# A change to a kernel

A Trainium2 kernel in raw Bass. Each change is traced through the code before it is run; then its result is given, and at the end why.

## The inputs

From the reference program:

~~~python
kernel_name = 'mk_gps_d2_gnn_r8_0c73e1'
~~~

The reference program's inputs, by name, type and shape:

~~~text
x: float32 [6250, 256]
src: int32 [200000]
dst: int32 [200000]
L0_gnn_W: float32 [256, 64]
L0_gnn_b: float32 [64]
L0_gnn_a_src: float32 [4, 64]
L0_gnn_a_dst: float32 [4, 64]
L0_mix_w_qkv: float32 [768, 256, 5]
L0_mix_bn_gamma: float32 [768]
L0_mix_bn_beta: float32 [768]
L0_mix_w_dw: float32 [768, 1, 5]
L0_mix_w_pw: float32 [768, 32, 1]
L0_mix_w_res: float32 [256, 512, 1]
L0_mix_b_res: float32 [256]
L0_ffn_Wg: float32 [256, 8]
L0_ffn_bg: float32 [8]
L0_ffn_bias: float32 [8]
L0_ffn_W1: float32 [8, 256, 512]
L0_ffn_b1: float32 [8, 512]
L0_ffn_W2: float32 [8, 512, 256]
L0_ffn_b2: float32 [8, 256]
L1_gnn_W: float32 [256, 256]
L1_gnn_attn_fc: float32 [4, 128]
L1_gnn_ln_gamma: float32 [256]
L1_gnn_ln_beta: float32 [256]
L1_gnn_ffn_w: float32 [256, 256]
L1_gnn_ffn_b: float32 [256]
L1_mix_Wqkv: float32 [256, 768]
L1_mix_Wproj: float32 [256, 256]
L1_mix_bproj: float32 [256]
L1_mix_ln_g: float32 [256]
L1_mix_ln_b: float32 [256]
L1_mix_Wg1: float32 [256, 64]
L1_mix_bg1: float32 [64]
L1_mix_Wg2: float32 [64, 256]
L1_mix_bg2: float32 [256]
L1_ffn_Wr: float32 [256, 8]
L1_ffn_br: float32 [8]
L1_ffn_W1: float32 [8, 256, 256]
L1_ffn_b1: float32 [8, 256]
L1_ffn_g1: float32 [8, 256]
L1_ffn_be1: float32 [8, 256]
L1_ffn_m1: float32 [8, 256]
L1_ffn_v1: float32 [8, 256]
L1_ffn_W2: float32 [8, 256, 256]
L1_ffn_b2: float32 [8, 256]
L1_ffn_g2: float32 [8, 256]
L1_ffn_be2: float32 [8, 256]
L1_ffn_m2: float32 [8, 256]
L1_ffn_v2: float32 [8, 256]
L1_ffn_Wo: float32 [8, 256, 256]
L1_ffn_bo: float32 [8, 256]
~~~

## The kernel

This version passes the check below. Parts that the changes do not touch are left out, as marked.

~~~python
import math
import numpy as np
import concourse.bass as bass
from concourse import mybir
from contextlib import ExitStack, contextmanager
F32 = mybir.dt.float32
BF16 = mybir.dt.bfloat16
I32 = mybir.dt.int32
U32 = mybir.dt.uint32
ALU = mybir.AluOpType
ACT = mybir.ActivationFunctionType
AX = mybir.AxisListType
ds = bass.ds
P = 128
N = 6250
NT = -(-N // P)
LAST = N - (NT - 1) * P
# ... lines 18 to 21 left out
KT = 8
STEP_RING = 4
# ... lines 24 to 27 left out
D = 256
NTP = NT + NT % 2
NPAD = NTP * P
HALF2 = NTP // 2
# ... lines 32 to 40 left out
    def __init__(self, eng, sem, per=0, turn=None):
        self.eng, self.sem, self.n, self.per, self.turn = eng, sem, 0, per, turn
# ... lines 43 to 68 left out
def stage_constants(nc, g, ctx):
    def sb(name, shape, dt=F32):
        return ctx.enter_context(nc.sbuf_tensor(name, shape, dt))
# ... lines 72 to 74 left out
    g.before = sb("before", [P, P])
# ... lines 76 to 79 left out
    with stage(nc) as own:
        made = own.enter_context(semaphore(nc, "iotas_made"))
        chain = own.enter_context(semaphore(nc, "const_chain"))
        with nc.Block() as block:
            @block.gpsimd
            def _(pool):
                nc.gpsimd.iota(g.iota_row[:, :], pattern=[[1, P]], base=0, channel_multiplier=0,
                               allow_small_or_imprecise_dtypes=True).then_inc(made, 1)
                nc.gpsimd.iota(g.lane[:, :], pattern=[[0, 1]], base=0, channel_multiplier=1,
                               allow_small_or_imprecise_dtypes=True).then_inc(made, 1)
                nc.gpsimd.memset(g.ones[:, :], 1.0).then_inc(made, 1)
            @block.vector
            def _(dve):
                dve.wait_ge(made, 3)
                nc.vector.tensor_scalar(g.ident[:, :], g.iota_row[:, :], g.lane[:, :], None, ALU.is_equal)
                nc.vector.tensor_scalar(g.ident_h[:, :], g.iota_row[:, :], g.lane[:, :], None, ALU.is_equal)
                nc.vector.memset(g.never[:, :], -BIG)
                nc.vector.tensor_scalar(g.before[:, :], g.iota_row[:, :], g.lane[:, :], None, ALU.is_gt)
# ... lines 98 to 104 left out
def stage_sort(nc, g, x, src, dst, ctx, slots_in):
    def sbp(name, shape, dt=F32):
        return ctx.enter_context(nc.sbuf_tensor(name, shape, dt))
# ... lines 108 to 127 left out
    with stage(nc) as own:
        def sb(name, shape, dt=F32):
            return own.enter_context(nc.sbuf_tensor(name, shape, dt))
        def sem(name):
            return own.enter_context(semaphore(nc, name))
# ... lines 133 to 148 left out
        padded = sb("padded", [P, NT, 2], I32)
        pad_key = sb("pad_key", [P, NT, 2], I32)
# ... lines 151 to 153 left out
        ps = own.enter_context(nc.psum_tensor("ps_keys", [P, 4, 512], F32))
# ... lines 155 to 157 left out
        ps_t = own.enter_context(nc.psum_tensor("ps_ends", [P, 512], F32))
        ps_b = own.enter_context(nc.psum_tensor("ps_pairs", [P, 2, 512], F32))
        cleared, loaded, iotas, counted = sem("last_cleared"), sem("edges_loaded"), sem("sort_iotas"), sem("blocks_counted")
# ... lines 161 to 166 stand in the diff
        turned = [sem("low_turned"), sem("high_turned")]
        kept = [sem("low_kept"), sem("high_kept")]
        at = [0, 0]
# ... lines 170 to 172 left out
        with nc.Block() as block:
            @block.sync
            def _(sp):
                sp.wait_ge(cleared, 2)
                sp.dma_start(srcs[:, 0:EC], src[0:EC * P].rearrange("(p j) -> p j", p=P)).then_inc(loaded, 16)
                sp.dma_start(dsts[:, 0:EC], dst[0:EC * P].rearrange("(p j) -> p j", p=P)).then_inc(loaded, 16)
                sp.dma_start(srcs[0:ER, EC:EJ], src[EC * P:E].rearrange("(p j) -> p j", j=1)).then_inc(loaded, 16)
                sp.dma_start(dsts[0:ER, EC:EJ], dst[EC * P:E].rearrange("(p j) -> p j", j=1)).then_inc(loaded, 16)
# ... lines 181 to 190 stand in the diff
                    sp.dma_start(g.row_list.rearrange("i (k n) -> (i k) n", n=P)[g0 * P:g1 * P, :].rearrange("(q p) n -> p q n", p=P),
                                 rows_t[:, g0:g1, :]).then_inc(list_out, 16)
                sp.wait_ge(list_out, 16 * len(LISTS))
            @block.gpsimd
            def _(pool):
                nc.gpsimd.iota(edge_of[:, :], pattern=[[-P, NT]], base=1 - P, channel_multiplier=0,
                               allow_small_or_imprecise_dtypes=True).then_inc(iotas, 1)
                nc.gpsimd.iota(lane_i[:, :], pattern=[[0, 1]], base=0, channel_multiplier=1).then_inc(iotas, 1)
                nc.gpsimd.iota(pad_no[:, :, :], pattern=[[0, NT], [P, 2]], base=0, channel_multiplier=1,
                               allow_small_or_imprecise_dtypes=True).then_inc(iotas, 1)
                nc.gpsimd.iota(padded[:, :, :], pattern=[[1, NT], [0, 2]], base=0, channel_multiplier=0).then_inc(iotas, 1)
# ... lines 202 to 207 stand in the diff
                act.wait_ge(loaded, 64)
                act.wait_ge(signed, 1)
                for b in range(NT):
# ... lines 211 to 215 left out
                for n, (what, k, _) in enumerate(steps):
                    for h in range(2):
                        to = keys[now[h]]
                        for c, (g0, g1) in enumerate(CHUNKS[h]):
                            lo, hi = g0 * P, g1 * P
                            act.wait_ge(turned[h], 2 * n + c + 1)
                            of = ps[:, 2 * h + c, 0:hi - lo]
# ... lines 223 to 268 left out
            def _(dve):
# ... lines 270 to 273 left out
                def exchange(of, to, lo, hi, bit):
                    step, n = 1 << bit, hi - lo
                    whole = n // (2 * step) * (2 * step)
# ... lines 277 to 316 left out
                def finish(h):
                    phase[h] += 1
                    dve.sem_inc(done[h], 1)
                def ready(h):
# ... lines 321 to 329 left out
                nc.vector.memset(dsts[:, EC:EJ], NPAD - 1).then_inc(cleared, 1)
# ... lines 331 to 364 left out
                for k in range(8, TOP + 1):
                    if k == TOP:
                        ready(0)
                        ready(1)
                        of, to = keys[now[0]], keys[1 - now[0]]
# ... lines 370 to 385 left out
                of, other = keys[now[0]][:, :].bitcast(I32), keys[1 - now[0]][:, :].bitcast(I32)
# ... lines 387 to 397 left out
def stage_aggregate(nc, g, tag, table, width, shared, rows, row_list, acc, top, guest):
    STEPS = TILES // KT
    TURNS = STEPS // STEP_RING
# ... lines 401 to 405 left out
    with stage(nc) as own:
        def sb(name, shape, dt=F32):
            return own.enter_context(nc.sbuf_tensor(name + tag, shape, dt))
        def sem(name):
            return own.enter_context(semaphore(nc, name + tag))
        got = sb("got", [P, STEP_RING, KT, width])
# ... lines 412 to 433 left out
        summed, added, chain, cleared = sem("summed"), sem("added"), sem("z_chain"), sem("acc_cleared")
# ... lines 435 to 437 left out
        block = own.enter_context(nc.Block())
# ... lines 439 to 446 left out
        def all_turns(eng, one_turn):
# ... lines 448 to 475 left out
        def _(sp):
            def load(turn, r, first):
                i = turn * STEP_RING + r
                if not (first and r < SPREAD_RING):
                    sp.wait_ge(hot_t_ready, i - (SPREAD_RING - 1))
                sp.dma_start(spread[:, r % SPREAD_RING, :], row_list[ds(i, 1), :].to_broadcast([P, KT * P])).then_inc(spread_in[r % SPREAD_RING], 16)
            def one_turn(turn, first, last):
                for r in range(STEP_RING):
                    load(turn, r, first)
                    guest.load(sp, turn, r)
            all_turns(sp, one_turn)
# ... lines 487 to 547 left out
        def _(dve):
# ... lines 549 to 625 left out
            def score_parts():
                link = Chain(dve, parted)
                of = rows[:, :].rearrange("p (t c) -> p t c", c=8)
# ... lines 629 to 651 left out
def stage_lower(nc, g, tag, acc):
    with stage(nc) as own:
        low = own.enter_context(nc.sbuf_tensor("low" + tag, [P, NT, 4], F32))
        chain = own.enter_context(semaphore(nc, "lower_chain" + tag))
        with nc.Block() as block:
            @block.vector
            def _(dve):
                link = Chain(dve, chain)
                sums = acc[:, :].rearrange("p (t w) -> p t w", w=AW)[:, 0:NT, 256:AW]
                bounds = g.rows[:, :].rearrange("p (t c) -> p t c", c=8)[:, 0:NT, 4:8]
                link(nc.vector.tensor_scalar(low[:, :, :], sums, LEAST, LOWER, ALU.is_lt, ALU.mult))
                nc.vector.tensor_tensor(bounds, bounds, low[:, :, :], ALU.subtract)
def aggregate_passes(nc, g, tag, table, width, shared, acc, top, guest):
    _, passes = nc.values_load_multi_w_load_instructions(g.passes[0:1, 0:1], min_val=1, max_val=MOST_PASSES)
# ... lines 666 to 670 left out
def stage_ln_stats(nc, g, tag, eps=1e-5, source=None):
# ... lines 672 to 675 left out
    with stage(nc) as own:
        def sem(name):
            return own.enter_context(semaphore(nc, name + tag))
        stats = own.enter_context(nc.sbuf_tensor("stats" + tag, [P, NTP * 6], F32))
        sd = own.enter_context(nc.sbuf_tensor("sd" + tag, [P, NTP], F32))
        got, spread, chain, rooted = sem("stat_got"), sem("spread"), sem("stat_chain"), sem("rooted")
# ... lines 682 to 701 left out
            def _(act):
                act.wait_ge(spread, 1)
                nc.scalar.activation(sd[:, :], sd[:, :], ACT.Sqrt).then_inc(rooted, 1)
def stage_l0_gnn_table(nc, g, w, w_t, b, a_src, a_dst, table):
    with stage(nc) as own:
        def sb(name, shape, dt=F32):
            return own.enter_context(nc.sbuf_tensor(name, shape, dt))
        def sem(name):
            return own.enter_context(semaphore(nc, name))
# ... lines 711 to 717 left out
        bias = sb("bias_bc", [P, 72])
# ... lines 719 to 727 left out
        row = sb("row0", [P, NTP, 72])
# ... lines 729 to 733 left out
        loaded, chain, prepared, biased = sem("w0_loaded"), sem("f0_chain"), sem("w0_prepared"), sem("b0_ready")
# ... lines 735 to 780 left out
            def _(pool):
                pool.wait_ge(maxes, 1)
                nc.gpsimd.partition_all_reduce(allmax[:, :], colmax[:, :], P, bass.bass_isa.ReduceOp.max).then_inc(reduced, 1)
# ... lines 784 to 889 left out
        def sb(name, shape, dt=F32):
            return own.enter_context(nc.sbuf_tensor(name, shape, dt))
        def sem(name):
            return own.enter_context(semaphore(nc, name))
# ... lines 894 to 899 left out
        loaded, made, seen, chain, root = sem("wq_loaded"), sem("bn_h"), sem("bn_seen"), sem("bn_chain"), sem("bn_root")
        laid, bd0 = sem("mix_laid"), sem("bd_zero")
        own.enter_context(nc.allow_non_contiguous_dma(reason="per channel columns"))
# ... lines 903 to 920 left out
            def _(pool):
                nc.gpsimd.memset(bd[:, :, :], 0.0).then_inc(bd0, 1)
# ... lines 923 to 938 left out
            def _(act):
                act.wait_ge(root, 1)
                nc.scalar.activation(tmp[:, :], tmp[:, :], ACT.Sqrt).then_inc(root, 1)
# ... lines 942 to 962 left out
class BallMix:
# ... lines 964 to 969 left out
    def enter(self, own):
        nc = self.nc
        def sb(name, shape, dt=F32):
            return own.enter_context(nc.sbuf_tensor(name, shape, dt))
        def sem(name):
            return own.enter_context(semaphore(nc, name))
        self.xin = sb("mix_xin", [P, 2, P])
# ... lines 977 to 991 left out
        self.banks = own.enter_context(nc.psum_tensor("ps_mix", [P, 3, 512], F32))
# ... lines 993 to 1005 left out
    def load(self, sp, turn, r):
        if r == 0 and self.has(turn):
            if self.later_than(turn, 1):
                sp.wait_ge(self.h_made, turn * 2)
            sp.dma_start(self.xin[:, :, :], self.mix.f_t[ds(turn, 1), :, :, :].rearrange("o p c n -> (o p) c n")).then_inc(self.x_in, 16)
    def tensor(self, pe, turn, r):
        nc, A, B, C = self.nc, self.banks[:, 0, :], self.banks[:, 1, :], self.banks[:, 2, :]
# ... lines 1013 to 1151 left out
def stage_l0_join(nc, g, x, mix, acc):
# ... lines 1153 to 1155 left out
    with stage(nc) as own:
        def sem(name):
            return own.enter_context(semaphore(nc, name))
        def sb(name, shape):
            return own.enter_context(nc.sbuf_tensor(name, shape, F32))
# ... lines 1161 to 1166 left out
        ft_ready, sq, edge, back, told = sem("ft_ready"), sem("ft_sq"), sem("x_edge"), sem("x_back"), sem("x_told")
        with nc.Block() as block:
            @block.sync
            def _(sp):
                half = NT // 2
                sp.dma_start(x2[:, 0:half, :], x[0:half * P, :].rearrange("(t p) d -> p t d", p=P)).then_inc(back, 16)
                sp.dma_start(x2[:, half:NT - 1, :], x[half * P:(NT - 1) * P, :].rearrange("(t p) d -> p t d", p=P)).then_inc(back, 16)
                sp.wait_ge(edge, 1)
                sp.dma_start(x2[0:LAST, NT - 1, :], x[(NT - 1) * P:N, :]).then_inc(back, 16)
# ... lines 1176 to 1218 left out
SUP = 7
SW = SUP * P
HW = SW // 2
SUPS = NT // SUP
EXPERTS = 8
assert SUPS * SUP == NT and HW <= 512
def stage_turn(nc, g, tag, fill, width, out=None, table=None, source=None, keep_xt=True, gate=None):
# ... lines 1226 to 1229 left out
    with stage(nc) as own:
        def sb(name, shape, dt=F32):
            return own.enter_context(nc.sbuf_tensor(name + tag, shape, dt))
        def sem(name):
            return own.enter_context(semaphore(nc, name + tag))
# ... lines 1235 to 1237 left out
        bias = sb("bias_bc", [P, width])
        fill(own, wl, bias)
        xs = sb("xs", [P, 2, D])
        st = sb("st", [P, 2, 2, P])
        row = sb("row", [P, 2, width])
# ... lines 1243 to 1249 left out
        with nc.Block() as block:
            if table is not None:
                @block.sync
                def _(sp):
                    def put(turn, r):
# ... lines 1255 to 1321 left out
            def _(dve):
# ... lines 1323 to 1328 left out
                def finish(turn, r, first):
                    i = turn * 2 + r
                    dve.wait_ge(rowed, i + 1)
                    if table is None and out is None:
                        nc.vector.tensor_tensor(row[:, r, :], ps_r[:, r, 0:width], bias[:, :], ALU.add).then_inc(row_ready, 1)
                        dve.wait_ge(row_ready, i + 1)
                        xr = g.x[:, ds(i, 1), :].rearrange("p t d -> p (t d)")
# ... lines 1336 to 1375 left out
def load_wide(nc, own, tag, pairs, biases=(), bias=None):
    loaded = own.enter_context(semaphore(nc, "wide_loaded" + tag))
    chain = own.enter_context(semaphore(nc, "wide_chain" + tag))
    parts = [own.enter_context(nc.sbuf_tensor(f"wide_part{k}" + tag, [P, b.shape[0]], F32)) for k, b in enumerate(biases)]
    with nc.allow_non_contiguous_dma(reason="columns of weights"), nc.Block() as block:
        @block.sync
        def _(sp):
            for to, of in pairs:
                sp.dma_start(to, of).then_inc(loaded, 16)
            for to, of in zip(parts, biases):
                sp.dma_start(to[:, :], of.rearrange("(o n) -> o n", o=1).to_broadcast([P, of.shape[0]])).then_inc(loaded, 16)
            sp.wait_ge(loaded, 16 * (len(pairs) + len(parts)))
# ... lines 1388 to 1398 left out
def stage_softmax8(nc, g, comb):
    with stage(nc) as own:
        m = own.enter_context(nc.sbuf_tensor("m_soft", [P, NTP], F32))
        chain = own.enter_context(semaphore(nc, "soft_chain"))
# ... lines 1403 to 1416 left out
            def _(act):
                act.wait_ge(dif, 1)
                nc.scalar.activation(lg, lg, ACT.Exp).then_inc(exped, 1)
class ExpertBias:
    def __init__(self, nc, g, own, tag, comb, b_out):
        self.nc, self.g, self.comb, self.b_out = nc, g, comb, b_out
# ... lines 1423 to 1427 left out
        self.zeroed, self.loaded, self.turned, self.staged, self.made, self.added = (
            own.enter_context(semaphore(nc, n + tag)) for n in ("bo_zero", "bo_in", "c_turned", "c_staged", "cb_made", "cb_added"))
    def load(self, sp):
        sp.wait_ge(self.zeroed, 1)
        for q in range(4):
            for v in range(4):
                at = 32 * q + 8 * v
                sp.dma_start(self.bo[at:at + 8, v, :], self.b_out).then_inc(self.loaded, 16)
        sp.wait_ge(self.loaded, 256)
# ... lines 1437 to 1442 left out
    def make(self, pe):
        nc = self.nc
        for k in range(self.groups):
            n = min(P, NTP * 8 - k * P)
            nc.tensor.transpose(self.ps_t[0:n, k * P:(k + 1) * P], self.comb[:, k * P:k * P + n], self.g.ident[:, :]).then_inc(self.turned, 1)
        pe.wait_ge(self.staged, 2)
        pe.wait_ge(self.loaded, 256)
        for j in range(HALF2):
            if j >= 2:
                pe.wait_ge(self.added, j - 1)
# ... lines 1453 to 1462 left out
    def add(self, dve, j, bank):
        dve.wait_ge(self.made, j + 1)
        two = self.g.x[:, ds(2 * j, 2), :]
        self.nc.vector.tensor_tensor(two, two, self.ps_b[:, bank, :].rearrange("p (t d) -> p t d", t=2), ALU.add).then_inc(self.added, 1)
def stage_expert_bias(nc, g, tag, comb, b_out):
    with stage(nc) as own:
        bias = ExpertBias(nc, g, own, tag, comb, b_out)
        with nc.Block() as block:
            @block.sync
            def _(sp):
                bias.load(sp)
            @block.scalar
            def _(act):
                bias.keep(act)
            @block.tensor
            def _(pe):
                bias.make(pe)
            @block.vector
            def _(dve):
                bias.clear()
                for j in range(HALF2):
                    bias.add(dve, j, j % 2)
SLOT_TILES = -(-((2 * N + EXPERTS * (P - 1)) // P) // 4) * 4
WIDE_E = 512
def stage_route(nc, g, comb):
    with stage(nc) as own:
        def sb(name, shape, dt=F32):
            return own.enter_context(nc.sbuf_tensor(name, shape, dt))
        def sem(name):
            return own.enter_context(semaphore(nc, name))
# ... lines 1493 to 1496 left out
        at = sb("at8", [P, NTP])
# ... lines 1498 to 1504 left out
        base = sb("base8", [P, 8])
# ... lines 1506 to 1516 left out
        with nc.Block() as block:
            @block.gpsimd
            def _(pool):
                nc.gpsimd.iota(tile_no[:, :], pattern=[[1, SLOT_TILES]], base=0, channel_multiplier=0,
                               allow_small_or_imprecise_dtypes=True).then_inc(iotas, 1)
            @block.scalar
            def _(act):
                act.wait_ge(dif, 1)
                nc.scalar.activation(m[1], m[1], ACT.Exp).then_inc(exped, 1)
            @block.tensor
            def _(pe):
# ... lines 1528 to 1533 left out
                nc.tensor.matmul(ps_b[:, 0:SLOT_TILES], g.ones[0:8, :], past[:, :], start=True, stop=True).then_inc(tiles_of, 1)
            @block.vector
            def _(dve):
                link = Chain(dve, chain)
                link(nc.vector.tensor_scalar(back8[:, :], g.iota_row[:, 0:8], -1.0, 8.0, ALU.mult, ALU.add))
                for k in range(2):
                    link(nc.vector.tensor_reduce(m[k], lg, AX.X, ALU.max))
                    link(nc.vector.tensor_tensor(eq[:, :, :], lg, wide(m[k]), ALU.is_equal))
                    back = back8[:, :].unsqueeze(1).to_broadcast([P, NTP, 8])
# ... lines 1543 to 1547 left out
                nc.vector.tensor_tensor(m[1], m[1], m[0], ALU.subtract).then_inc(dif, 1)
# ... lines 1549 to 1555 left out
                dve.sem_inc(counted, 1)
# ... lines 1557 to 1561 left out
                dve.sem_inc(ends, 1)
# ... lines 1563 to 1576 left out
                nc.vector.tensor_scalar(g.tile_expert[:, :], ps_b[0:1, 0:SLOT_TILES], float(EXPERTS - 1), None, ALU.min)
# ... lines 1578 to 1584 left out
def stage_send(nc, g, w1, b1, w2, slots_in):
    RING = 4
    TURNS = (NT - 1) // RING
    assert TURNS * RING == NT - 1
# ... lines 1589 to 1595 stand in the diff
        with nc.Block() as block:
            @block.sync
            def _(sp):
                for e in range(EXPERTS):
                    sp.dma_start(g.w1s[:, e * 2:e * 2 + 2, :], w1[e].rearrange("(c p) n -> p c n", p=P)).then_inc(weights, 16)
                    sp.dma_start(g.w2s[:, e * 4:e * 4 + 4, :], w2[e].rearrange("(c p) n -> p c n", p=P)).then_inc(weights, 16)
                    sp.dma_start(g.b1s[:, e, :], b1[e:e + 1, :].to_broadcast([P, WIDE_E])).then_inc(weights, 16)
                sp.wait_ge(weights, 16 * 3 * EXPERTS)
                for r in range(RING):
                    sp.wait_ge(sent[r], 32 * TURNS + (32 if r == 0 else 0))
            @block.vector
            def _(dve):
                def row(turn, r, first):
                    t = turn * RING + r
# ... lines 1610 to 1617 stand in the diff
                    for r in range(RING):
                        row(turn, r, False)
# ... lines 1620 to 1636 stand in the diff
    with stage(nc) as own:
        def sb(name, shape, dt=F32):
            return own.enter_context(nc.sbuf_tensor(name, shape, dt))
        def sem(name):
# ... lines 1641 to 1653 stand in the diff
        def later(turn, r, by):
            return turn + (r + by) // RING, (r + by) % RING
        def all_turns(eng, steps):
            def one(turn, first, last):
# ... lines 1658 to 1665 left out
            one(0, True, False)
            with eng.Fori(1, TURNS - 1) as turn:
                one(turn, False, False)
            one(TURNS - 1, False, True)
# ... lines 1670 to 1673 left out
        with nc.Block() as block:
            @block.sync
            def _(sp):
                def load(turn, r, new, first):
# ... lines 1678 to 1692 stand in the diff
            def _(pe):
                def turn_x(turn, r, new, first):
                    j = turn * RING + r
                    pe.wait_ge(loaded[r], turn * 16 + 16)
                    if not new:
                        pe.wait_ge(x_kept, j - 1)
                    for c in range(2):
                        last = nc.tensor.transpose(ps_x[:, r % 2, c * P:(c + 1) * P], xin[:, r, c * P:(c + 1) * P], g.ident[:, :])
                    last.then_inc(x_turned, 1)
                def widen(turn, r, new, first):
# ... lines 1703 to 1705 left out
                    if not new:
# ... lines 1707 to 1748 left out
            def _(dve):
                def bias(turn, r, new, first):
# ... lines 1751 to 1753 left out
                    if not new:
# ... lines 1755 to 1757 left out
                def keep_y(turn, r, new, first):
                    j = turn * RING + r
                    dve.wait_ge(y_made, j + 1)
                    if not first:
# ... lines 1762 to 1830 stand in the diff
            return own.enter_context(nc.sbuf_tensor(name, shape, dt))
        def sem(name):
            return own.enter_context(semaphore(nc, name))
# ... lines 1834 to 1842 left out
        zero, loaded, made, biased, wide = sem("a1_zero"), sem("l1_loaded"), sem("a1_made"), sem("b1_made"), sem("bet_spread")
        with nc.allow_non_contiguous_dma(reason="columns of weights"), nc.Block() as block:
            @block.sync
            def _(sp):
# ... lines 1847 to 1851 left out
                sp.dma_start(bg[:, :], bg1.rearrange("(o n) -> o n", o=1).to_broadcast([P, 64])).then_inc(loaded, 16)
                sp.wait_ge(zero, 1)
                for h in range(4):
                    at = 64 * (h % 2)
                    sp.dma_start(a[at:at + 64, h // 2, h:h + 1], attn[h:h + 1, 64:128].rearrange("o d -> d o")).then_inc(loaded, 16)
                    sp.dma_start(a[at:at + 64, h // 2, 4 + h:5 + h], attn[h:h + 1, 0:64].rearrange("o d -> d o")).then_inc(loaded, 16)
# ... lines 1858 to 1870 left out
            def _(dve):
# ... lines 1872 to 1874 left out
                for c in range(2):
                    nc.vector.tensor_copy(bet_w[:, c, :], bet[:, c:c + 1].to_broadcast([P, P])).then_inc(wide, 1)
# ... lines 1877 to 1882 left out
def fill_folded(nc, gamma, beta, w, b):
    def fill(own, wl, bias):
        def sb(name, shape, dt=F32):
            return own.enter_context(nc.sbuf_tensor(name, shape, dt))
        def sem(name):
            return own.enter_context(semaphore(nc, name))
# ... lines 1889 to 1894 left out
        loaded, biased, wide = sem("f_loaded"), sem("f_biased"), sem("f_spread")
        with nc.allow_non_contiguous_dma(reason="columns of weights"), nc.Block() as block:
            @block.sync
            def _(sp):
                sp.dma_start(raw[:, :, :], w.rearrange("(c p) n -> p c n", p=P)).then_inc(loaded, 16)
                sp.dma_start(gam[:, :], gamma.rearrange("(c p) -> p c", p=P)).then_inc(loaded, 16)
                sp.dma_start(bet[:, :], beta.rearrange("(c p) -> p c", p=P)).then_inc(loaded, 16)
                sp.dma_start(bb[:, :], b.rearrange("(o n) -> o n", o=1).to_broadcast([P, D])).then_inc(loaded, 16)
                sp.wait_ge(loaded, 64)
            @block.tensor
            def _(pe):
                pe.wait_ge(loaded, 64)
                pe.wait_ge(wide, 2)
                for c in range(2):
                    last = nc.tensor.matmul(psb[:, 0:D], bet_w[:, c, :], raw[:, c, :], start=(c == 0), stop=(c == 1))
                last.then_inc(biased, 1)
            @block.vector
            def _(dve):
                dve.wait_ge(loaded, 64)
                for c in range(2):
                    nc.vector.tensor_copy(bet_w[:, c, :], bet[:, c:c + 1].to_broadcast([P, P])).then_inc(wide, 1)
                    nc.vector.tensor_scalar(wl[:, c, :], raw[:, c, :], gam[:, c:c + 1], None, ALU.mult)
                dve.wait_ge(biased, 1)
                nc.vector.tensor_tensor(bias[:, :], psb[:, 0:D], bb[:, :], ALU.add)
    return fill
def stage_second_norm(nc, g, rstd2):
    with stage(nc) as own:
        chain, rooted = own.enter_context(semaphore(nc, "n2_chain")), own.enter_context(semaphore(nc, "n2_root"))
        with nc.Block() as block:
            @block.vector
            def _(dve):
                link = Chain(dve, chain)
                link(nc.vector.tensor_tensor(rstd2[:, :], g.rstd[:, :], g.rstd[:, :], ALU.mult))
                link(nc.vector.tensor_tensor(rstd2[:, :], rstd2[:, :], g.var[:, :], ALU.mult))
                link(nc.vector.tensor_scalar(rstd2[:, :], rstd2[:, :], 1e-5, None, ALU.add))
                dve.wait_ge(rooted, 1)
                link(nc.vector.reciprocal(rstd2[:, :], rstd2[:, :]))
            @block.scalar
            def _(act):
                act.wait_ge(chain, 3)
                nc.scalar.activation(rstd2[:, :], rstd2[:, :], ACT.Sqrt).then_inc(rooted, 1)
def stage_l1_peaks(nc, g, mix, hg, w_qkv, wq_t, b_proj):
# ... lines 1937 to 1940 left out
    with stage(nc) as own:
        def sb(name, shape, dt=F32):
            return own.enter_context(nc.sbuf_tensor(name, shape, dt))
        def sem(name):
            return own.enter_context(semaphore(nc, name))
# ... lines 1946 to 1951 left out
        loaded, made, seen, wide, spread = sem("mix_loaded"), sem("k_made"), sem("k_seen"), sem("k_wide"), sem("k_spread")
        chain, gelued, biased, kept, masked, lowered = sem("k_chain"), sem("gelued"), sem("x_biased"), sem("mix_kept"), sem("masked"), sem("k_lowered")
        with nc.allow_non_contiguous_dma(reason="row of bias"), nc.Block() as block:
            @block.sync
            def _(sp):
                sp.dma_start(wkv[:, :, :], w_qkv[:, D:3 * D].rearrange("(c p) n -> p c n", p=P)).then_inc(loaded, 16)
                sp.dma_start(wqt[:, :, :], wq_t.rearrange("(c p) n -> p c n", p=P)).then_inc(loaded, 16)
                sp.dma_start(bp[:, :], b_proj.rearrange("(o n) -> o n", o=1).to_broadcast([P, D])).then_inc(loaded, 16)
# ... lines 1960 to 1970 left out
            def _(act):
                nc.scalar.activation(hg[:, :], hg[:, :], ACT.Gelu).then_inc(gelued, 1)
# ... lines 1973 to 1992 left out
            def _(dve):
# ... lines 1994 to 2002 left out
                nc.vector.tensor_tensor(g.x[:, :, :], g.x[:, :, :], bp[:, :].unsqueeze(1).to_broadcast([P, NTP, D]), ALU.add).then_inc(biased, 1)
# ... lines 2004 to 2012 left out
class GateMix:
# ... lines 2014 to 2019 left out
    def enter(self, own):
        nc = self.nc
        def sb(name, shape, dt=F32):
            return own.enter_context(nc.sbuf_tensor(name, shape, dt))
        def sem(name):
            return own.enter_context(semaphore(nc, name))
        self.xin = sb("gate_xin", [P, 2, 2, P])
# ... lines 2027 to 2036 left out
        self.banks = own.enter_context(nc.psum_tensor("ps_gate_mix", [P, 4, 512], F32))
        self.x_in, self.kv_made, self.kv_kept, self.used = sem("gm_x_in"), sem("gm_kv_made"), sem("gm_kv_kept"), sem("gm_used")
# ... lines 2039 to 2052 left out
    def out_tile(self, turn, r, behind=0):
# ... lines 2054 to 2061 left out
    def load(self, sp, turn, r):
# ... lines 2063 to 2207 left out
def stage_l1_messages(nc, g, acc, top, table):
    with stage(nc) as own:
        def sb(name, shape, dt=F32):
            return own.enter_context(nc.sbuf_tensor(name, shape, dt))
        def sem(name):
            return own.enter_context(semaphore(nc, name))
# ... lines 2214 to 2221 left out
        with nc.Block() as block:
            @block.sync
            def _(sp):
                for s in range(SUPS):
                    if s >= 2:
                        sp.wait_ge(wh_used, s - 1)
                    sp.dma_start(wh[:, s % 2, :, :], table[s * SW:(s + 1) * SW, 0:D].rearrange("(t p) d -> p t d", p=P)).then_inc(wh_in[s % 2], 16)
            @block.gpsimd
            def _(pool):
                pool.wait_ge(peak, 1)
                nc.gpsimd.partition_all_reduce(ga[:, :], gm[:, :], P, bass.bass_isa.ReduceOp.max).then_inc(reduced, 1)
            @block.scalar
            def _(act):
                act.wait_ge(low, 1)
                nc.scalar.activation(ex[:, :, :], ex[:, :, :], ACT.Exp).then_inc(exped, 1)
# ... lines 2237 to 2254 left out
def stage_ffn(nc, g, comb, w1, w2, wo, bn1, bn2):
    EPS = 0.001
    with stage(nc) as own:
        def sb(name, shape, dt=F32):
            return own.enter_context(nc.sbuf_tensor(name, shape, dt))
        def sem(name):
            return own.enter_context(semaphore(nc, name))
# ... lines 2262 to 2272 left out
        p_in, root, ready, chain = sem("bn_in"), sem("bnf_root"), sem("bnf_ready"), sem("bnf_chain")
        h_made, h_ready, y_made, y_used, o_own = sem("hf_made"), sem("hf_ready"), sem("yf_made"), sem("yf_used"), sem("own_ready")
        with nc.Block() as block:
            @block.sync
            def _(sp):
# ... lines 2278 to 2282 left out
                def load(pair, par):
                    for k in range(3):
                        for c in range(2):
                            sp.dma_start(ws[:, par, k, c, :], views[k][ds((pair * 2 + par) * 2 + c, 1), :, :].rearrange("o p n -> (o p) n"))\
                              .then_inc(w_in[par], 16)
# ... lines 2288 to 2294 left out
            def _(pe):
# ... lines 2296 to 2306 left out
                def step(pair, par, s, ahead):
# ... lines 2308 to 2312 left out
                    for k in range(SUP):
                        pe.wait_ge(y_used, q * SUP + (k + 1))
# ... lines 2315 to 2336 left out
            def _(act):
                act.wait_ge(chain, 1)
                nc.scalar.activation(scale[:, :, :], scale[:, :, :], ACT.Sqrt).then_inc(root, 1)
                act.sem_inc(h_ready, 4)
                act.wait_ge(ready, 2)
                def step(pair, par, s, first):
                    q = (pair * 2 + par) * SUPS + s
                    for l, h in enumerate((h1, h2)):
                        if l == 1 and not first:
                            act.wait_ge(y_made, q * SUP)
# ... lines 2347 to 2372 left out
            def _(dve):
# ... lines 2374 to 2379 left out
                dve.sem_inc(ready, 1)
                link(nc.vector.tensor_tensor(shift[:, :, :], par_in[:, :, 0, :], par_in[:, :, 3, :], ALU.subtract))
                link(nc.vector.tensor_tensor(shift[:, :, :], shift[:, :, :], scale[:, :, :], ALU.mult))
                nc.vector.tensor_tensor(shift[:, :, :], shift[:, :, :], par_in[:, :, 2, :], ALU.add).then_inc(ready, 1)
                dve.sem_inc(y_used, 3)
                def step(pair, par, s):
                    q = (pair * 2 + par) * SUPS + s
                    for k in range(SUP):
                        dve.wait_ge(y_made, q * SUP + (k + 1))
                        dve.wait_ge(y_used, q * SUP + (k + 2))
                        t = s * SUP + k
                        xr = g.x[:, ds(t, 1), :].rearrange("p t d -> p (t d)")
                        nc.vector.scalar_tensor_tensor(xr, ps_y[:, k % 4, 0:D], comb[:, ds(t * 8 + pair * 2 + par, 1)], xr,
                                                       ALU.mult, ALU.add).then_inc(y_used, 1)
                with dve.Fori(0, EXPERTS // 2) as pair:
                    for par in range(2):
                        with dve.Fori(0, SUPS) as s:
                            step(pair, par, s)
def build_all(nc, A, out):
    table0 = nc.dram_tensor("table0", [NPAD, 68], F32).ap()
    ball_rows = nc.dram_tensor("ball_rows", [NTP, P, 2, P], F32).ap()
# ... lines 2401 to 2408 stand in the diff
        g.row_list = nc.dram_tensor("row_list", [TILES // KT, KT * P], BF16).ap()
        stage_constants(nc, g, ctx)
        g.rows = ctx.enter_context(nc.sbuf_tensor("rows", [P, NTP * 8], F32))
        g.top = ctx.enter_context(nc.sbuf_tensor("top", [P, KT, 4], F32))
        g.x = ctx.enter_context(nc.sbuf_tensor("x_res", [P, NTP, D], F32))
        g.mean = ctx.enter_context(nc.sbuf_tensor("ln_mean", [P, NTP], F32))
        g.rstd = ctx.enter_context(nc.sbuf_tensor("ln_rstd", [P, NTP], F32))
        g.var = ctx.enter_context(nc.sbuf_tensor("ln_var", [P, NTP], F32))
        stage_sort(nc, g, A["x"], A["src"], A["dst"], ctx, slots_in)
        with ExitStack() as mid:
# ... lines 2419 to 2430 left out
            with ExitStack() as own:
                acc = own.enter_context(nc.sbuf_tensor("acc0", [P, NTP * AW], F32))
                aggregate_passes(nc, g, "_0", table0, 68, True, acc, g.top, BallMix(nc, g, mix))
                stage_l0_join(nc, g, A["x"], mix, acc)
        with ExitStack() as own:
# ... lines 2436 to 2438 left out
            g.share = own.enter_context(nc.sbuf_tensor("share", [P, 2, NTP], F32))
            g.slot = own.enter_context(nc.sbuf_tensor("slot", [P, 2, NTP], U32))
            g.tile_expert = own.enter_context(nc.sbuf_tensor("tile_expert", [1, SLOT_TILES], I32))
            comb = own.enter_context(nc.sbuf_tensor("comb0", [P, NTP * 8], F32))
            stage_ln_stats(nc, g, "_1")
            def fill(own, wl, bias):
                load_wide(nc, own, "_1", [(wl[:, :, :], A["L0_ffn_Wg"].rearrange("(c p) n -> p c n", p=P))],
                          [A["L0_ffn_bg"], A["L0_ffn_bias"]], bias)
# ... lines 2447 to 2454 stand in the diff
            mix = Space()
            mix.f_t, mix.x_t, mix.h_t = ball_rows, x_rows, hidden_rows
            mix.w_qkv, mix.wq_t, mix.k_low = A["L1_mix_Wqkv"], A["L1_mix_Wq_t"], k_low
            mix.w_proj, mix.wg2, mix.bg2 = A["L1_mix_Wproj"], A["L1_mix_Wg2"], A["L1_mix_bg2"]
            mix.wkv, mix.wqt, mix.small, mix.mask = sbm("wkv", [P, 2, 512]), sbm("wqt", [P, 2, D]), sbm("wg2", [65, D]), sbm("head_mask", [P, P])
            with ExitStack() as own:
                g.xt = own.enter_context(nc.sbuf_tensor("xt2", [P, 2, NPAD], F32))
# ... lines 2462 to 2465 left out
                stage_turn(nc, g, "_2", fill_l1(nc, A["L1_gnn_W"], A["L1_gnn_W_t"], A["L1_gnn_attn_fc"], A["L1_mix_ln_g"], A["L1_mix_ln_b"],
                                                A["L1_mix_Wg1"], A["L1_mix_bg1"]), 328, table=table1, gate=(hg, rstd2))
                stage_l1_peaks(nc, g, mix, hg, A["L1_mix_Wqkv"], A["L1_mix_Wq_t"], A["L1_mix_bproj"])
# ... lines 2469 to 2477 left out
        with ExitStack() as own:
            g.xt = own.enter_context(nc.sbuf_tensor("xt3", [P, 2, NPAD], F32))
            comb = own.enter_context(nc.sbuf_tensor("comb1", [P, NTP * 8], F32))
# ... lines 2481 to 2490 left out
        with nc.Block() as block:
            @block.sync
            def _(sp):
                sp.dma_start(out[0:(NT - 1) * P, :].rearrange("(t p) d -> p t d", p=P), g.x[:, 0:NT - 1, :]).then_inc(saved, 16)
                sp.dma_start(out[(NT - 1) * P:N, :], g.x[0:LAST, NT - 1, :]).then_inc(saved, 16)
                sp.wait_ge(saved, 32)
# ... lines 2497 to 2522 left out
~~~

## The check

Each version is built for the chip and then run in the instruction-level simulator with its race detector on. The run must end, and the outputs must be finite and agree with the reference within bounds. A version can fail by a data race, a semaphore race, a deadlock, NaN or inf, wrong values, a read of memory that it has not written, or a refusal by the build. The simulator fills memory that was never written with NaN and refuses most reads of bytes that still belong to an earlier tile.

## Change 1, to the kernel above

~~~diff
--- before.py
+++ after.py
@@ -161,6 +161,7 @@
         sums, ends, ends_t, past_ready, blocks_of = sem("count_sums"), sem("ends_made"), sem("ends_turned"), sem("past_ready"), sem("pair_blocks")
         chain, signed = sem("sort_chain"), sem("lane_signed")
         nought = sb("nought", [P, D])
+        blank_row = sb("blank_row", [P, SLOT_TILES], I32)
         nought_made, slots_clear = sem("nought_made"), sem("slots_clear")
         x_blank, x_loaded = sem("x_blank"), sem("x_loaded")
         done = [sem("low_phase_done"), sem("high_phase_done")]
@@ -181,10 +182,12 @@
                 sp.dma_start(g.x[:, 0:NT - 1, :], x[0:(NT - 1) * P, :].rearrange("(t p) d -> p t d", p=P)).then_inc(x_loaded, 16)
                 sp.wait_ge(x_blank, 1)
                 sp.dma_start(g.x[0:LAST, NT - 1, :], x[(NT - 1) * P:N, :]).then_inc(x_loaded, 16)
-                sp.wait_ge(nought_made, 1)
-                sp.dma_start(slots_in.rearrange("(t p) d -> p t d", p=P),
-                             nought[:, :].unsqueeze(1).to_broadcast([P, slots_in.shape[0] // P, D])).then_inc(slots_clear, 16)
-                sp.wait_ge(slots_clear, 16)
+                sp.wait_ge(nought_made, 2)
+                slot_rows = slots_in.rearrange("(t p) d -> p t d", p=P)
+                sp.dma_start(slot_rows[:, :, 0:D], nought[:, :].unsqueeze(1).to_broadcast([P, SLOT_TILES, D])).then_inc(slots_clear, 16)
+                with nc.allow_non_contiguous_dma(reason="one word of each row"):
+                    sp.dma_start(slot_rows[:, :, D:D + 1].bitcast(I32), blank_row[:, :].unsqueeze(2)).then_inc(slots_clear, 16)
+                sp.wait_ge(slots_clear, 32)
                 sp.wait_ge(x_loaded, 32)
                 for c, (g0, g1) in enumerate(LISTS):
                     sp.wait_ge(list_kept, c + 1)
@@ -202,6 +205,7 @@
                 nc.gpsimd.iota(pair_no[:, :], pattern=[[1, PAIRS]], base=0, channel_multiplier=0,
                                allow_small_or_imprecise_dtypes=True).then_inc(iotas, 1)
                 nc.gpsimd.memset(nought[:, :], 0.0).then_inc(nought_made, 1)
+                nc.gpsimd.iota(blank_row[:, :], pattern=[[P, SLOT_TILES]], base=2 * NPAD, channel_multiplier=1).then_inc(nought_made, 1)
                 nc.gpsimd.memset(g.x[:, NT - 1:NTP, :], 0.0).then_inc(x_blank, 1)
             @block.scalar
             def _(act):
@@ -1589,7 +1593,9 @@
     with stage(nc) as own:
         def sem(name):
             return own.enter_context(semaphore(nc, name))
-        xn = own.enter_context(nc.sbuf_tensor("xn_send", [P, RING, D], F32))
+        xn = own.enter_context(nc.sbuf_tensor("xn_send", [P, RING, 2, D + 1], F32))
+        home = own.enter_context(nc.sbuf_tensor("home_row", [P, NTP, 2], I32))
+        homes = sem("homes_made")
         st = own.enter_context(nc.sbuf_tensor("slot_send", [P, RING, 2], U32))
         ready, weights = sem("row_to_send"), sem("expert_weights_in")
         sent = [sem(f"row_sent{r}") for r in range(RING)]
@@ -1610,8 +1616,11 @@
                     if not first:
                         dve.wait_ge(sent[r], turn * 32)
                     nc.vector.tensor_copy(st[:, r, :].unsqueeze(2), g.slot[:, :, ds(t, 1)]).then_inc(ready, 1)
-                    nc.vector.tensor_scalar(xn[:, r, :], g.x[:, ds(t, 1), :].rearrange("p t d -> p (t d)"),
-                                            g.mean[:, ds(t, 1)], g.rstd[:, ds(t, 1)], ALU.subtract, ALU.mult).then_inc(ready, 1)
+                    nc.vector.tensor_copy(xn[:, r, :, D:D + 1].bitcast(I32), home[:, ds(t, 1), :].rearrange("p t k -> p k t")).then_inc(ready, 1)
+                    for k in range(2):
+                        nc.vector.tensor_scalar(xn[:, r, k, 0:D], g.x[:, ds(t, 1), :].rearrange("p t d -> p (t d)"),
+                                                g.mean[:, ds(t, 1)], g.rstd[:, ds(t, 1)], ALU.subtract, ALU.mult).then_inc(ready, 1)
+                dve.wait_ge(homes, 1)
                 for r in range(RING):
                     row(0, r, True)
                 with dve.Fori(1, TURNS) as turn:
@@ -1620,17 +1629,18 @@
                 row(TURNS, 0, False)
             @block.gpsimd
             def _(pool):
+                nc.gpsimd.iota(home[:, :, :], pattern=[[P, NTP], [NPAD, 2]], base=0, channel_multiplier=1).then_inc(homes, 1)
                 def send(turn, r, lanes):
-                    pool.wait_ge(ready, turn * (2 * RING) + (2 * r + 2))
+                    pool.wait_ge(ready, turn * (4 * RING) + (4 * r + 4))
                     pool.nop(nofuse=True)
                     for k in range(2):
                         pool.indirect_dma_start(slots_in, bass.IndirectOffsetOnAxis(ap=st[0:lanes, r, k:k + 1], axis=0),
-                                                xn[0:lanes, r, :], None).then_inc(sent[r], 16)
+                                                xn[0:lanes, r, k, :], None).then_inc(sent[r], 16)
                 with pool.Fori(0, TURNS) as turn:
                     for r in range(RING):
                         send(turn, r, P)
                 send(TURNS, 0, LAST)
-def stage_experts(nc, g, slots_in, slots_out):
+def stage_experts(nc, g, slots_in, y_rows):
     RING = 4
     TURNS = SLOT_TILES // RING
     PE_, DVE_ = mybir.EngineType.PE, mybir.EngineType.DVE
@@ -1641,13 +1651,15 @@
             return own.enter_context(semaphore(nc, name))
         def pb(name):
             return own.enter_context(nc.psum_tensor(name, [P, 2, 512], F32))
-        xin = sb("xin_e", [P, RING, D])
+        xin = sb("xin_e", [P, RING, D + 1])
+        home = sb("home_e", [P, RING, 1], U32)
         xt = sb("xt_e", [P, 2, 2, P])
         h = sb("h_e", [P, 2, WIDE_E])
         ht = sb("ht_e", [P, 2, 4, P])
         y = sb("y_e", [P, RING, D])
         ps_x, ps_h, ps_ht, ps_y = pb("ps_xe"), pb("ps_he"), pb("ps_hte"), pb("ps_ye")
         loaded = [sem(f"x_in{r}") for r in range(RING)]
+        home_kept = sem("home_kept_e")
         out = [sem(f"y_out{r}") for r in range(RING)]
         x_turned, x_kept, h_made, h_ready = sem("x_turned_e"), sem("x_kept_e"), sem("h_made_e"), sem("h_ready_e")
         h_turned, ht_ready, y_made, y_kept = sem("h_turned_e"), sem("ht_ready_e"), sem("y_made_e"), sem("y_kept_e")
@@ -1678,15 +1690,25 @@
                     j = turn * RING + r
                     if not first:
                         sp.wait_ge(x_turned, j - (RING - 1))
+                        sp.wait_ge(home_kept, j - (RING - 1))
                     sp.dma_start(xin[:, r, :], slots_in[ds(j * P, P), :]).then_inc(loaded[r], 16)
                 all_turns(sp, [(0, load)])
             @block.gpsimd
             def _(pool):
+                def keep_home(turn, r, new, first):
+                    pool.wait_ge(loaded[r], turn * 16 + 16)
+                    if not first:
+                        pool.wait_ge(out[r], turn * 16)
+                    pool.nop(nofuse=True)
+                    nc.gpsimd.tensor_copy(home[:, r, :], xin[:, r, D:D + 1].bitcast(U32)).then_inc(home_kept, 1)
                 def put(turn, r, new, first):
                     j = turn * RING + r
+                    pool.wait_ge(home_kept, j + 1)
                     pool.wait_ge(y_kept, j + 1)
-                    pool.dma_start(slots_out[ds(j * P, P), :], y[:, r, :]).then_inc(out[r], 16)
-                all_turns(pool, [(0, put)])
+                    pool.nop(nofuse=True)
+                    pool.indirect_dma_start(y_rows, bass.IndirectOffsetOnAxis(ap=home[:, r, :], axis=0),
+                                            y[:, r, :], None).then_inc(out[r], 16)
+                all_turns(pool, [(2, keep_home), (0, put)])
                 for r in range(RING):
                     pool.wait_ge(out[r], 16 * TURNS)
             @block.tensor
@@ -1762,69 +1784,60 @@
                         dve.wait_ge(out[r], turn * 16)
                     nc.vector.tensor_copy(y[:, r, :], ps_y[:, r % 2, 0:D]).then_inc(y_kept, 1)
                 all_turns(dve, [(2, bias), (0, keep_y)])
-def stage_collect(nc, g, comb, b2, slots_out):
-    RING = 4
-    TURNS = (NT - 1) // RING
+def stage_collect(nc, g, comb, b2, y_rows):
     with stage(nc) as own:
         def sem(name):
             return own.enter_context(semaphore(nc, name))
-        got = own.enter_context(nc.sbuf_tensor("got_y", [P, RING, 2, D], F32))
-        st = own.enter_context(nc.sbuf_tensor("slot_back", [P, RING, 2], U32))
+        got = own.enter_context(nc.sbuf_tensor("got_y", [P, 2, 2, SUP, D], F32))
         bias = ExpertBias(nc, g, own, "_1", comb, b2)
-        ready, added = sem("slots_ready"), sem("y_added")
-        back = [sem(f"y_back{r}") for r in range(RING)]
+        added, used = sem("y_added"), sem("y_used")
+        back = [sem("y_back0"), sem("y_back1")]
         with nc.Block() as block:
             @block.sync
             def _(sp):
+                def load(s):
+                    if s >= 2:
+                        sp.wait_ge(used, s - 1)
+                    whole = SUP - 1 if s == SUPS - 1 else SUP
+                    for k in range(2):
+                        at = k * NPAD + s * SW
+                        sp.dma_start(got[:, s % 2, k, 0:whole, :], y_rows[at:at + whole * P, :].rearrange("(t p) d -> p t d", p=P))\
+                            .then_inc(back[s % 2], 16)
+                        if whole < SUP:
+                            sp.dma_start(got[0:LAST, s % 2, k, whole, :], y_rows[at + whole * P:at + whole * P + LAST, :]).then_inc(back[s % 2], 16)
+                load(0)
+                load(1)
                 bias.load(sp)
+                for s in range(2, SUPS):
+                    load(s)
             @block.scalar
             def _(act):
                 bias.keep(act)
             @block.tensor
             def _(pe):
                 bias.make(pe)
-            @block.gpsimd
-            def _(pool):
-                def fetch(turn, r, lanes):
-                    pool.wait_ge(ready, turn * RING + (r + 1))
-                    pool.nop(nofuse=True)
-                    for k in range(2):
-                        pool.indirect_dma_start(got[0:lanes, r, k, :], None, slots_out,
-                                                bass.IndirectOffsetOnAxis(ap=st[0:lanes, r, k:k + 1], axis=0)).then_inc(back[r], 16)
-                with pool.Fori(0, TURNS) as turn:
-                    for r in range(RING):
-                        fetch(turn, r, P)
-                fetch(TURNS, 0, LAST)
             @block.vector
             def _(dve):
-                def slots(turn, r):
-                    nc.vector.tensor_copy(st[:, r, :].unsqueeze(2), g.slot[:, :, ds(turn * RING + r, 1)]).then_inc(ready, 1)
-                def add(turn, r, lanes):
-                    t = turn * RING + r
-                    dve.wait_ge(back[r], turn * 32 + 32)
-                    xr = g.x[0:lanes, ds(t, 1), :].rearrange("p t d -> p (t d)")
+                def add(t):
+                    s, lanes = t // SUP, LAST if t == NT - 1 else P
                     for k in range(2):
-                        nc.vector.scalar_tensor_tensor(xr, got[0:lanes, r, k, :], g.share[0:lanes, k, ds(t, 1)], xr,
-                                                       ALU.mult, ALU.add).then_inc(added, 1)
-                        dve.wait_ge(added, t * 2 + (k + 1))
+                        if k == 1 or t >= 1:
+                            dve.wait_ge(added, 2 * t + k)
+                        last = nc.vector.scalar_tensor_tensor(g.x[0:lanes, t, :], got[0:lanes, s % 2, k, t % SUP, :], g.share[0:lanes, k, t:t + 1],
+                                                              g.x[0:lanes, t, :], ALU.mult, ALU.add)
+                        last.then_inc(added, 1)
                 bias.clear()
-                for r in range(RING):
-                    slots(0, r)
-                with dve.Fori(0, TURNS - 1) as turn:
-                    for r in range(RING):
-                        add(turn, r, P)
-                        slots(turn + 1, r)
-                        if r % 2:
-                            bias.add(dve, turn * (RING // 2) + r // 2, r // 2)
-                            dve.wait_ge(bias.added, turn * (RING // 2) + (r // 2 + 1))
-                for r in range(RING):
-                    add(TURNS - 1, r, P)
-                    if r == 0:
-                        slots(TURNS, 0)
-                    if r % 2:
-                        bias.add(dve, (TURNS - 1) * (RING // 2) + r // 2, r // 2)
-                add(TURNS, 0, LAST)
-                bias.add(dve, HALF2 - 1, 0)
+                for t in range(NT):
+                    if t % SUP == 0:
+                        s = t // SUP
+                        dve.wait_ge(back[s % 2], 32 * (s // 2 + 1) + (32 if s == SUPS - 1 else 0))
+                    add(t)
+                    if t % SUP == SUP - 1:
+                        dve.wait_ge(added, 2 * t + 2)
+                        dve.sem_inc(used, 1)
+                for j in range(HALF2):
+                    dve.wait_ge(added, min(4 * j + 4, 2 * NT))
+                    bias.add(dve, j, j % 2)
 def fill_l1(nc, w, w_t, attn, gamma, beta, wg1, bg1):
     def fill(own, wl, bias):
         def sb(name, shape, dt=F32):
@@ -2401,8 +2414,8 @@
     x_rows = nc.dram_tensor("x_rows", [NTP, P, D], F32).ap()
     k_low = nc.dram_tensor("k_low", [1, D], F32).ap()
     hidden_rows = nc.dram_tensor("hidden_rows", [NTP, P, 64], F32).ap()
-    slots_in = nc.dram_tensor("slots_in", [SLOT_TILES * P, D], F32).ap()
-    slots_out = nc.dram_tensor("slots_out", [SLOT_TILES * P, D], F32).ap()
+    slots_in = nc.dram_tensor("slots_in", [SLOT_TILES * P, D + 1], F32).ap()
+    y_rows = nc.dram_tensor("y_rows", [2 * NPAD + SLOT_TILES * P, D], F32).ap()
     table1 = nc.dram_tensor("table1", [NPAD, AW], F32).ap()
     with ExitStack() as ctx:
         g = Space()
@@ -2447,8 +2460,8 @@
             stage_turn(nc, g, "_1", fill, 8, out=comb, keep_xt=False)
             stage_route(nc, g, comb)
             stage_send(nc, g, A["L0_ffn_W1"], A["L0_ffn_b1"], A["L0_ffn_W2"], slots_in)
-            stage_experts(nc, g, slots_in, slots_out)
-            stage_collect(nc, g, comb, A["L0_ffn_b2"], slots_out)
+            stage_experts(nc, g, slots_in, y_rows)
+            stage_collect(nc, g, comb, A["L0_ffn_b2"], y_rows)
         with ExitStack() as mid:
             def sbm(name, shape):
                 return mid.enter_context(nc.sbuf_tensor(name, shape, F32))
~~~

### Trace

1. Hunks in order.
 - Sort, allocation: new `blank_row` [P, SLOT_TILES] I32.
 - Sort, SP: `nought_made` wait goes 1 to 2; `slots_in` is cleared by two DMAs (columns 0:D, column D); `slots_clear` wait goes 16 to 32.
 - Sort, Pool: an iota into `blank_row`.
 - Send, allocation: `xn` becomes [P, 4, 2, 257]; `home` [P, NTP, 2] and `homes` are new.
 - Send, DVE and Pool: a copy of the home row, two normalised rows, four `ready` increments a row, and an iota into `home`.
 - Experts: `xin` is one word wider, new `home` and `home_kept`, one more wait in the load, `keep_home` on Pool, and `put` becomes a scatter into `y_rows`.
 - Collect: ring gathers give way to plain loads of `got` [P, 2, 2, 7, 256], with `used`, two `back` semaphores and an unrolled DVE loop.
 - Build: `slots_in` width D+1, `y_rows` [2*NPAD + SLOT_TILES*P, D], changed calls.

2. Constants. NT = 49, LAST = 106, NTP = 50, NPAD = 6400, SUP = SUPS = 7, SW = 896. SLOT_TILES: (12500 + 1016)/128 rounds up to 106, then to 108. `slots_in` has 13824 rows and `y_rows` has 12800 + 13824 = 26624.

3. Does each blank slot get a legal, unique home? The iota gives 12800 + 128t + p at [p, t], and `"(t p) d -> p t d"` puts that at row 128t + p. The range is 12800 to 26623, so it is in bounds and no two repeat. Dtype is I32 on both sides through `.bitcast(I32)`, so a DMA from SP makes no cast. The 4-byte runs are 13824 descriptors over 16 engines, about 864 each, below the 65,535 the Trainium skill gives in its DMA page.

4. Can the clearing DMAs start before their sources? Pool increments `nought_made` once after the memset and once for the iota, and SP waits for 2, which needs both. The two DMAs are unordered with each other, but columns 0:256 and column 256 share no element. Both are awaited by `wait_ge(slots_clear, 32)`, so the send stage finds them landed, given that stages follow one another.

5. Send, counts. Each row increments `ready` by 1 + 1 + 2 = 4. Pool waits `turn * 16 + 4r + 4`: turn 0, r 0: 4; turn 5, r 2: 92; the tail `send(12, 0, LAST)`: 196 = 49 * 4. DVE increments in queue order, so the value cannot be met by other rows. Overwriting `xn[:, r]` in turn 1 waits `sent[r]` at 32, both scatters full. SP's final waits, 32*12 plus 32 for r 0, still match.

6. Send, the home word. `home[p, t, k]` = p + 128t + 6400k, written by Pool and guarded by `dve.wait_ge(homes, 1)` before the first row. The copy has [P, 2, 1] on both sides and both are I32. DVE works in fp32, exact below 2^24 by the skill's Vector page; the maximum is 12799. Column D and columns 0:D are disjoint, so no DVE write depends on another. Scatter source [lanes, 257] matches the `slots_in` row of 257. Only 106 lanes go in tile 48, so rows of tokens 6250 and up are never sent.

7. Experts, xin. Load j (from 4 on) waits `x_turned` and `home_kept` at j - 3: for j = 4, 1 each, so both readers of ring slot 0 are done. Could Pool and SP block each other? With the lead of 2, Pool runs keep_home 0, 1, then 2, put 0, 3, put 1, 4, put 2. keep_home(4) waits `loaded[0]` at 32 and `out[0]` at 16. Load 4 needs only home_kept 1, and put 0 was issued earlier. No cycle there.

8. Does `first` describe the shifted item in `keep_home`? The body of `all_turns` is left out. If it stayed true for j = 4 and 5, the wait on `out[r]` would be lost and `home` could be rewritten under a scatter. The printed `turn_x` and `bias` take `new` through the same helper, and `later` exists to shift both indices; nothing printed shows a wrong flag. It stays a small open risk.

9. Experts, the scatter. The Pool copy takes U32 to U32 in SBUF, values under 26624, legal for GpSimd. `put` waits `home_kept` at j + 1 and `y_kept` at j + 1, so the offsets have landed before the descriptors are made; the GPSIMD page warns that program order alone is not enough between cores, and this wait covers that. `keep_y` reuses `y[:, r]` only after `out[r]` reaches turn*16. Each put adds 16; 27 turns end at 432, as the last wait asks. Homes are unique across slots: each token owns k*6400 + token, each blank owns its own spare row.

10. Are all rows that collect reads written? Every token below 6250 sends both k, and all 108 tiles are put. Reads for s = 6: k*6400 + 5376 for 6 whole tiles, then 106 rows from k*6400 + 6144, ending at token 6249. Nothing from 6250 up is read. In `got`, only lanes 0:106 of tile 48 are used.

11. Collect, semaphores. `back[0]`: s = 0 32, s = 2 64, s = 4 96, s = 6 has four DMAs, 160; the wait is 32*4 + 32 = 160. `back[1]` goes 32, 64, 96. Load 2 waits used 1, load 6 waits used 5, so s = 4 is finished with the same half. `used` rises by `sem_inc` only after `wait_ge(added, 2t + 2)`, which is completion rather than dispatch. Only one group is in flight per `back` semaphore.

12. Does SP stall DVE? `bias.load` waits `zeroed`, and `bias.clear()` is first on DVE; that load needs nothing from the adds. PE stalls at j = 2 until `bias.add(0)`, which comes after all adds; the adds need SP only. The removed gather block takes `ready` and its waits with it, and no wait on them is left.

13. Collect, values. Each add waits for the previous `added` (2t, then 2t + 1), covering the in-place read of g.x. `bias.add(24)` waits min(100, 98) = 98, all adds done. Bank is j % 2, equal to the old r // 2 on the ring. Operands start at partition 0, so the two-quadrant hazard does not arise.

14. Space. `xn` grows from 4096 to 8224 bytes, `home` in send takes 400 and `blank_row` 432. `got` grows from 8192 to 28672. The whole total cannot be formed; g.x at 51200 and the expert weights at 81920 with `got` make about 162 KB, leaving near 46 KB of the 208 for constants and sort's kept arrays. No overflow is shown.

15. Weighing. No fault closed. The riskiest new access is the scatter through `home` in the experts stage, closed by `pool.wait_ge(home_kept, j + 1)` before it and `pool.wait_ge(out[r], turn * 16)` before the rewrite. Leftover doubts are the unseen flag and the unseen space total. The forecast is a pass.

Verdict before the run: it passes the check (chance of passing: 86 in 100).

### Result

The version passed the check.

## Why change 1 passed

A near version produced NaN or inf:

~~~text
NonfiniteError: y_rows has 5632 nan elements, 2.455357142857143%
~~~

From that version to this one:

~~~diff
--- before.py
+++ after.py
@@ -1700,4 +1700,5 @@
                     if not first:
                         pool.wait_ge(out[r], turn * 16)
+                    pool.nop(nofuse=True)
                     nc.gpsimd.tensor_copy(home[:, r, :], xin[:, r, D:D + 1].bitcast(U32)).then_inc(home_kept, 1)
                 def put(turn, r, new, first):
@@ -1798,7 +1799,11 @@
                     if s >= 2:
                         sp.wait_ge(used, s - 1)
+                    whole = SUP - 1 if s == SUPS - 1 else SUP
                     for k in range(2):
-                        sp.dma_start(got[:, s % 2, k, :, :], y_rows[k * NPAD + s * SW:k * NPAD + (s + 1) * SW, :].rearrange("(t p) d -> p t d", p=P))\
+                        at = k * NPAD + s * SW
+                        sp.dma_start(got[:, s % 2, k, 0:whole, :], y_rows[at:at + whole * P, :].rearrange("(t p) d -> p t d", p=P))\
                             .then_inc(back[s % 2], 16)
+                        if whole < SUP:
+                            sp.dma_start(got[0:LAST, s % 2, k, whole, :], y_rows[at + whole * P:at + whole * P + LAST, :]).then_inc(back[s % 2], 16)
                 load(0)
                 load(1)
@@ -1825,5 +1830,6 @@
                 for t in range(NT):
                     if t % SUP == 0:
-                        dve.wait_ge(back[t // SUP % 2], 32 * (t // SUP // 2 + 1))
+                        s = t // SUP
+                        dve.wait_ge(back[s % 2], 32 * (s // 2 + 1) + (32 if s == SUPS - 1 else 0))
                     add(t)
                     if t % SUP == SUP - 1:
~~~

The easiest place to break was collect's last load. Only tokens 0 to 6249 receive a home from stage_send: `send(TURNS, 0, LAST)` stops at 106 lanes, and blank slots go to rows 12800 and up. In each k half, rows 6250 to 6399 of `y_rows` are therefore never written.

The near version loaded `y_rows[k * NPAD + s * SW:k * NPAD + (s + 1) * SW, :]` for every s. At s = 6, k = 0 that is rows 5376 to 6271, of which 6250 to 6271 are unwritten: 22 rows * 256 = 5632 elements, out of 896 * 256 = 229376, or 2.455357 %. Both numbers are the message's. The later lanes' disuse did not help: the read itself was refused.

Here `whole = SUP - 1 if s == SUPS - 1 else SUP` and the `got[0:LAST, ...]` DMA end at row 6249. The last group then has four DMAs, and `(32 if s == SUPS - 1 else 0)` raises the wait on `back[0]` to 160, their full count. The rule that unwritten memory reads as NaN comes from the check's text, and the message shows that a DMA source is tested. The difference in `pool.nop(nofuse=True)` does not touch these rows; its effect alone is not run.

On a chip. No chip run of this version is shown, and a pass in the simulator leaves that open.

The trace in hindsight. The forecast was right. Step 10 decided it: reads end at token 6249 and nothing from 6250 up is touched. Step 11 correctly closed the matching semaphore count, 160.

Step 14 is false in "leaving near 46 KB of the 208": 51200 + 81920 + 28672 = 161792 bytes, so of about 208 KiB about 51,000 bytes remain before the other buffers.

Step 2 is false in "rounds up to 106": `(2 * N + EXPERTS * (P - 1)) // P` floors 13516 / 128 to 105, and only the division by 4 rounds up, to 27 * 4. The 108 it ends with is right, so nothing later changes.

Step 8 rested on the left-out body of `all_turns`, and step 14 on a total that cannot be formed. The pass shows that the build found space and that no fault from the `first` flag appeared in this run; it does not show the flag's code.

To carry over. When a gather by index is replaced by plain block loads from a scattered DRAM buffer, compare the last block's row range with the rows actually scattered, padding included, and recount the semaphore if that block is split.
